# A change to a kernel

A Trainium2 kernel in raw Bass. Each change is traced through the code before it is run; then its result is given, and at the end why.

## The inputs

From the reference program:

~~~python
kernel_name = 'mk_decoder_preln_d2_seqx_r4_5e934d'
~~~

The reference program's inputs, by name, type and shape:

~~~text
x: float32 [8, 512, 256]
ctx_1024: float32 [8, 512, 256]
fside_BxSxS2_0: float32 [8, 512, 512]
mask_BxSxS2_ik1: int32 [8, 512, 512]
L0_attn_Wq: float32 [256, 256]
L0_attn_bq: float32 [256]
L0_attn_Wk: float32 [256, 256]
L0_attn_bk: float32 [256]
L0_attn_Wv: float32 [256, 256]
L0_attn_bv: float32 [256]
L0_attn_Wo: float32 [256, 256]
L0_attn_bo: float32 [256]
L0_xattn_w_q: float32 [256, 256]
L0_xattn_w_kv: float32 [512, 256]
L0_xattn_w_out: float32 [256, 256]
L0_xattn_b_out: float32 [256]
L0_ffn_w_gate: int32 [768, 256]
L0_ffn_w_up: int32 [768, 256]
L0_ffn_w_down: int32 [256, 768]
L1_attn_q_w: float32 [256, 256]
L1_attn_q_b: float32 [256]
L1_attn_kv_w: float32 [256, 512]
L1_attn_kv_b: float32 [512]
L1_attn_o_w: float32 [256, 256]
L1_attn_o_b: float32 [256]
L1_xattn_wq_k: float32 [256, 256]
L1_xattn_wq_b: float32 [256]
L1_xattn_wk_k: float32 [256, 256]
L1_xattn_wk_b: float32 [256]
L1_xattn_wv_k: float32 [256, 256]
L1_xattn_wv_b: float32 [256]
L1_xattn_wo_k: float32 [256, 256]
L1_xattn_wo_b: float32 [256]
L1_ffn_w1: float32 [1024, 256]
L1_ffn_w2: float32 [256, 1024]
~~~

## The kernel

This version passes the check below. Parts that the changes do not touch are left out, as marked.

~~~python
from contextlib import ExitStack
import numpy as np
import concourse.bass as bass
from concourse import mybir
from concourse.alu_op_type import AluOpType as ALU
ACT = mybir.ActivationFunctionType
AX = mybir.AxisListType
F32 = mybir.dt.float32
BF16 = mybir.dt.bfloat16
I32 = mybir.dt.int32
P = 128
B, S, D, H = 8, 512, 256, 16
DH = D // H
T = S // P
F = D // P
G = H // 4
HID0, HID1 = 768, 1024
NH0, NH1 = HID0 // P, HID1 // P
EPS = 1e-5
NPART = 6 * DH
R_POS = NPART
R_MAX = NPART + 2
K_MAX, K_ALL = NPART + 2, NPART + 5
Q_PARTS = (0, 0, 1, 1, 0, 2)
K_PARTS = (0, 1, 0, 1, 2, 0)
ISCALE = 1.0 / DH ** 0.5
NEG_CAUSAL = -float(2.0 ** 100)
NEG_MASK = 999292928.0 / ISCALE
MAGIC = 12582912.0
NW = 3
class Phase:
    def __init__(self, name, n, src, dst, causal=False, rope=False, cross=False, weighted=False):
        self.name, self.n, self.src, self.dst = name, n, src, dst
        self.causal, self.rope, self.cross, self.weighted = causal, rope, cross, weighted
        self.w = n % 2
    def q0(self, kt):
        return P * kt if self.causal else 0
    def keys(self, qt):
        return P * (qt + 1) if self.causal else S
class Step:
    def __init__(self, tail, unit, new):
        self.tail, self.unit, self.new = tail, unit, new
EARLY_HEADS = 6
SLOTS = G * T
def max_items(who, h):
    return [("max", who, h, qt) for qt in range(T)]
def order_of(step):
    side = [[] for _ in range(SLOTS + 1)]
    maxima = [[] for _ in range(SLOTS)]
    if step.unit:
        for h in range(EARLY_HEADS, H):
            maxima[h - EARLY_HEADS] = max_items("unit", h)
            if h % 4 == 3:
                side[h - EARLY_HEADS + 1] += [("neg", "unit", h // 4), ("negT", "unit", h // 4)]
        for g in range(G - 1):
            side[T * g + 5] += [("gather", g, "unit")]
    if step.tail:
        side[0] += [("gather", G - 1, "tail")]
        side[1] += [("turn", 0), ("turn", 1)]
        side[2] += [("out", 0), ("out", 1)]
    if step.new:
        ph = step.new[0]
        rope = {x: [("rope", x)] * ph.rope for x in "qk"}
        side[0] = [("stats",)] + side[0] + [("norm",)]
        side[1] += [("xT", 0), ("xT", 1)]
        if ph.cross:
            side[1] += [("k", 0), ("k", 1)]
            side[2] += [("cast1", "k"), ("q", 0), ("q", 1)]
            side[3] += [("cast2", "k"), ("cast1", "q")]
            side[4] += [("cast2", "q")]
        else:
            side[2] += [("q", 0), ("q", 1)]
            side[3] += rope["q"] + [("cast1", "q"), ("k", 0), ("k", 1)]
            side[4] += [("cast2", "q")] + rope["k"] + [("cast1", "k")]
            side[5] += [("cast2", "k")]
        side[6] += [("res",), ("v", 0)]
        side[7] += [("v", 1)]
        if ph.weighted:
            for i in range(T):
                side[4 + i] += [("mask", i), ("mask", T + i)]
        for h in range(EARLY_HEADS):
            maxima[SLOTS - EARLY_HEADS + h] = max_items("new", h)
            if h % 4 == 3:
                side[SLOTS - EARLY_HEADS + h + 1] += [("neg", "new", h // 4), ("negT", "new", h // 4)]
    items = []
    for u in range(SLOTS + 1):
        m = maxima[u] if u < SLOTS else []
        if step.unit and u < SLOTS:
            items += [("scores", u, 0)] + m[:1] + [("scores", u, 1)] + m[1:2]
        else:
            items += m[:2]
        items += side[u] + m[2:3]
        if step.unit and u >= 1:
            if step.unit[0].weighted:
                items.append(("weigh", u - 1))
            items.append(("values", u - 1))
            if (u - 1) % T == T - 1:
                items.append(("save", (u - 1) // T))
        items += m[3:]
    return items
RING_ITEMS = ("gather", "turn", "out", "max", "negT", "xT", "q", "k", "v")
class Places:
    def __init__(self, steps):
        self.n = {}
        total = {}
        for t, step in enumerate(steps):
            for item in order_of(step):
                kind = item[0]
                keys = [kind] + ["ring"] * (kind in RING_ITEMS)
                self.n[(t, item)] = {key: total.get(key, 0) for key in keys}
                for key in keys:
                    total[key] = total.get(key, 0) + 1
        self.total = total
    def ring(self, t, item):
        return self.n[(t, item)]["ring"]
    def count(self, t, item):
        return self.n[(t, item)][item[0]]
    def has(self, t, item):
        return (t, item) in self.n
def clear_all(nc, sems):
    numbers = sorted(s.num for s in sems)
    assert numbers == list(range(numbers[0], numbers[0] + len(numbers)))
    nc.sync.sem_clear(range(numbers[0], numbers[-1] + 1))
    nc.all_engine_barrier()
class Attention:
    SEMS = ("x_in ctx_in stats_made rstd_made eps_added xn_made xres_made v_init filled free0 free1 free2 "
            "rope_turned rope_sin rope_cos rope_made cast_made part_made parts_out stack_q_in stack_k_in scores_made "
            "probs_made values_made acc_saved inv_made neg1_made neg2_made neg3_made neg_made max_rows_in y_out "
            "mask_in0 mask_in1 mask_made g_in0 g_in1 g_in2 g_in3 pool_weighed dve_weighed slope_in").split()
    def __init__(self, nc, ctx, dram, group):
        self.nc, self.dram, self.group = nc, dram, group
        def sb(name, shape, dt):
            return ctx.enter_context(nc.sbuf_tensor(f"{name}_g{group}", shape, dt))
        def ps(name, shape, dt):
            return ctx.enter_context(nc.psum_tensor(f"{name}_g{group}", shape, dt))
        self.weights = sb("weights", [P, 2, 4, F, D], F32)
        self.bias_col = sb("bias_col", [P, 2, 2, F], F32)
        self.bias_v = sb("bias_v", [P, 2, D], F32)
        self.bias_o = sb("bias_o", [P, 2, D], F32)
        self.ident = sb("ident", [P, P], F32)
        self.ident_b = sb("ident_b", [P, P], BF16)
        self.tri_qk = sb("tri_qk", [P, P], BF16)
        self.tri_kq = sb("tri_kq", [P, P], BF16)
        self.diag = sb("diag", [P, P], BF16)
        self.qs = sb("qs", [P, 2, H, S], BF16)
        self.ks = sb("ks", [P, 2, H, S], BF16)
        self.v = sb("v", [P, 2, T, H, 32], F32)
        self.probs = sb("probs", [P, 2, 4, S], F32)
        self.xin = sb("xin", [P, T, D], F32)
        self.xres = sb("xres", [P, 2, T, D], F32)
        self.xn = sb("xn", [P, T, D], F32)
        self.xnT = sb("xnT", [P, F, S], F32)
        self.ctxT = sb("ctxT", [P, F, S], F32)
        self.f32 = {"q": sb("q32", [P, F, S], F32), "k": sb("k32", [P, F, S], F32)}
        self.parts = sb("parts", [P, 3, F, S], BF16)
        self.bn = sb("bn", [P, T, 6], F32)
        self.mv = sb("mv", [P, T, 2], F32)
        self.veps = sb("veps", [P, T], F32)
        self.mhalf = sb("mhalf", [P, T], F32)
        self.rstd = sb("rstd", [P, T], F32)
        self.mx = sb("mx", [P, 2, T, 4], F32)
        self.mr = sb("mr", [P, 2, T, 4], F32)
        self.mp = sb("mp", [P, 2, T, 3, 4], BF16)
        self.mrows = sb("mrows", [12, 2, S], BF16)
        self.o_sum = sb("o_sum", [P, S], F32)
        self.inv = sb("inv", [P, T, 4], F32)
        self.o_norm = sb("o_norm", [P, T, D], F32)
        self.oT = sb("oT", [P, F, S], F32)
        self.y = sb("y", [P, T, D], F32)
        if group == 0:
            self.cos = sb("cos", [P, S], F32)
            self.sin = sb("sin", [P, S], F32)
            self.turned = sb("turned", [P, F, S], F32)
        else:
            self.ones_right = sb("ones_right", [P, 32], F32)
            self.diag2 = sb("diag2", [P, P], BF16)
            self.gT = sb("gT", [P, T, S], F32)
            self.maskT = sb("maskT", [P, 2, T, S], BF16)
            self.mneg = sb("mneg", [P, 2, T, S], BF16)
            self.mask_raw = self.xn[:].rearrange("p t f -> p (t f)").bitcast(I32).rearrange("p (a c) -> p a c", a=2)
            self.wprobs = sb("wprobs", [P, 4, S], F32)
        self.e = [ps(f"e{i}", [P, 2, S], F32) for i in range(2)]
        self.acc = ps("acc", [P, S], F32)
        self.w = [ps(f"w{i}", [P, S], F32) for i in range(NW)]
        self.sem = {name: ctx.enter_context(nc.semaphore(f"{name}_{group}")) for name in self.SEMS}
        self.setup_sem = [ctx.enter_context(nc.semaphore(f"setup{i}_{group}")) for i in range(3)]
    def setup(self, phases):
        nc, d, s = self.nc, self.dram, self.setup_sem
        loads, made, _ = s
        with nc.Block() as block:
            @block.sync
            def _(sp):
                n = 0
                def load(dst, src):
                    nonlocal n
                    sp.dma_start(dst, src).then_inc(loads, 16)
                    n += 16
                for ph in phases:
                    load(self.weights[:, ph.w, :, :, :], d["w_attn"][ph.n].rearrange("m (f p) o -> p m f o", p=P))
                    for m in range(2):
                        load(self.bias_col[:, ph.w, m, :], d["b_col"][ph.n, m])
                    load(self.bias_v[:, ph.w, :], d["b_attn"][ph.n, 2:3, :].broadcast_to([P, D]))
                    load(self.bias_o[:, ph.w, :], d["b_attn"][ph.n, 3:4, :].broadcast_to([P, D]))
                load(self.ident[:], d["ident"])
                load(self.ident_b[:], d["mats"][0])
                load(self.tri_qk[:], d["mats"][1])
                load(self.tri_kq[:], d["mats"][2])
                load(self.diag[:], d["mats"][3])
                if self.group == 0:
                    load(self.cos[:], d["rope"][0])
                    load(self.sin[:], d["rope"][1])
                else:
                    load(self.diag2[:], d["mats"][4])
                for par in range(2):
                    load(self.ks[R_POS:K_ALL, par, :, :], d["key_rows"])
                    load(self.qs[R_POS:R_MAX, par, :, :], d["slopes"][0])
                sp.wait_ge(loads, n)
            @block.vector
            def _(dve):
                nc.vector.memset(self.mhalf[:], -0.5).then_inc(made, 1)
                if self.group == 1:
                    nc.vector.memset(self.ones_right[:, 0:16], 0.0).then_inc(made, 1)
                    nc.vector.memset(self.ones_right[:, 16:32], 1.0).then_inc(made, 1)
        self.clear(s)
    def clear(self, sems):
        clear_all(self.nc, sems)
    def block(self, steps):
        nc = self.nc
        pl = Places(steps)
        with nc.Block() as block:
            @block.sync
            def _(sp):
                self.sync_program(sp, steps, pl)
            @block.gpsimd
            def _(pool):
                self.pool_program(pool, steps, pl)
            @block.scalar
            def _(act):
                self.act_program(act, steps, pl)
            @block.vector
            def _(dve):
                self.dve_program(dve, steps, pl)
            @block.tensor
            def _(pe):
                self.pe_program(pe, steps, pl)
        self.clear(self.sem.values())
    def fill_wait(self, pe, k):
        if k >= NW:
            pe.wait_ge(self.sem[f"free{k % NW}"], k // NW)
    def filled_wait(self, eng, k):
        eng.wait_ge(self.sem["filled"], k + 1)
    def freed(self, ins, k):
        ins.then_inc(self.sem[f"free{k % NW}"], 1)
    def taken_wait(self, eng, pl, t, item):
        if pl.has(t, item):
            k = pl.ring(t, item)
            eng.wait_ge(self.sem[f"free{k % NW}"], k // NW + 1)
    def pe_past(self, eng, pl, t, item):
        if pl.has(t, item):
            eng.wait_ge(self.sem["filled"], pl.ring(t, item) + 1)
    def sync_program(self, sp, steps, pl):
        d, s = self.dram, self.sem
        news = [t for t, st in enumerate(steps) if st.new]
        masks = 0
        y_n = 0
        g_n = [0] * T
        for t, st in enumerate(steps):
            if st.new:
                ph, b, par = st.new
                n = news.index(t)
                if n:
                    sp.wait_ge(s["xn_made"], n)
                    sp.wait_ge(s["xres_made"], n)
                sp.dma_start(self.xin[:], d[ph.src][b].rearrange("(t p) f -> p t f", p=P)).then_inc(s["x_in"], 16)
                if ph.cross:
                    self.pe_past(sp, pl, t - 1, ("v", 1))
                    sp.dma_start(self.ctxT[:], d["ctxT"][b].rearrange("(f p) c -> p f c", p=P)).then_inc(s["ctx_in"], 16)
                if self.group == 1:
                    if self.units_before(steps, t):
                        sp.wait_ge(s["values_made"], self.units_before(steps, t))
                    sp.dma_start(self.qs[R_POS:R_MAX, par, :, :], d["slopes"][1 if ph.n == 2 else 0]).then_inc(s["slope_in"], 16)
            if st.unit and st.unit[0].weighted and not (t and steps[t - 1].unit[0].weighted):
                for kt in range(T):
                    sp.dma_start(self.gT[:, kt, :], d["gT"][st.unit[1], kt * P:(kt + 1) * P, :]).then_inc(s[f"g_in{kt}"], 16)
                    g_n[kt] += 1
            for item in order_of(st):
                kind = item[0]
                if kind == "out" and item[1] == 1:
                    ph, b, par = st.tail
                    self.taken_wait(sp, pl, t, ("out", 1))
                    sp.dma_start(d[ph.dst][b].rearrange("(t p) f -> p t f", p=P), self.y[:]).then_inc(s["y_out"], 16)
                    y_n += 1
                elif kind == "cast2":
                    ph, b, par = st.new
                    x = item[1]
                    n = pl.count(t, item)
                    sp.wait_ge(s["part_made"], 2 * n + 2)
                    scr = d[f"scr_{x}"]
                    if news.index(t):
# ... lines 300 to 318 left out
                elif kind == "negT":
                    ph, b, par = st.unit if item[1] == "unit" else st.new
                    n = pl.count(t, item)
                    self.taken_wait(sp, pl, t, item)
# ... lines 323 to 328 left out
                elif kind == "values" and st.unit[0].weighted and item[1] >= 12 and t + 1 < len(steps) \
                        and steps[t + 1].unit and steps[t + 1].unit[0].weighted:
                    kt = item[1] - 12
                    U = pl.count(t, ("weigh", item[1]))
                    sp.wait_ge(s["pool_weighed"], U + 1)
                    sp.wait_ge(s["dve_weighed"], U + 1)
                    sp.dma_start(self.gT[:, kt, :], d["gT"][steps[t + 1].unit[1], kt * P:(kt + 1) * P, :]).then_inc(s[f"g_in{kt}"], 16)
                    g_n[kt] += 1
        tot = pl.total
# ... lines 338 to 350 left out
    def pool_program(self, pool, steps, pl):
        nc, s = self.nc, self.sem
        news = [t for t, st in enumerate(steps) if st.new]
        for t, st in enumerate(steps):
            for item in order_of(st):
# ... lines 356 to 362 left out
                elif kind == "xT" and item[1] == 1:
                    ph, b, par = st.new
                    if self.units_before(steps, t):
                        pool.wait_ge(s["values_made"], self.units_before(steps, t))
                    nc.gpsimd.memset(self.v[:, par, :, :, 16:32], 0.0 if ph.weighted else 1.0).then_inc(s["v_init"], 1)
                elif kind == "rope":
                    n = pl.count(t, item)
# ... lines 370 to 388 left out
                elif kind == "weigh":
                    u = item[1]
                    U = pl.count(t, item)
# ... lines 392 to 398 left out
    def units_before(self, steps, t):
        return 16 * sum(bool(q.unit) for q in steps[:t])
    def g_loads(self, steps, t):
        return sum(bool(q.unit and q.unit[0].weighted) for q in steps[:t + 1])
    def act_program(self, act, steps, pl):
        nc, s = self.nc, self.sem
        masks = 0
        for t, st in enumerate(steps):
            for item in order_of(st):
                kind = item[0]
                if kind == "scores":
                    ph, b, par = st.unit
                    _, u, half = item
                    U = pl.count(t, item) // 2
# ... lines 413 to 418 left out
                elif kind == "save":
                    n = pl.count(t, item)
                    act.wait_ge(s["values_made"], pl.count(t, ("values", 4 * item[1] + 3)) + 1)
                    g = item[1]
                    self.pe_past(act, pl, t, ("gather", g - 1, "unit") if g else ("gather", G - 1, "tail"))
                    nc.scalar.activation(self.o_sum[:], self.acc[:], ACT.Copy).then_inc(s["acc_saved"], 1)
                elif kind == "turn":
# ... lines 426 to 480 left out
    def rope_count(self, pl, t, x):
        return pl.count(t, ("rope", x))
    def dve_program(self, dve, steps, pl):
        nc, s = self.nc, self.sem
        news = [t for t, st in enumerate(steps) if st.new]
        for t, st in enumerate(steps):
            for item in order_of(st):
# ... lines 488 to 533 left out
                elif kind == "max":
                    _, who, h, qt = item
                    ph, b, par = st.unit if who == "unit" else st.new
                    k = pl.ring(t, item)
                    bank = self.w[k % NW]
                    place = (h // 4) % 2
                    self.filled_wait(dve, k)
                    if ph.weighted:
                        if who == "new":
                            dve.wait_ge(s["mask_made"], 8 * self.masked(steps, t))
# ... lines 544 to 593 left out
                elif kind == "weigh":
                    u = item[1]
                    U = pl.count(t, item)
# ... lines 597 to 603 left out
    def gather_rings(self, pl):
        return sorted(pl.ring(t, it) for (t, it) in pl.n if it[0] == "gather")
    def masked(self, steps, t):
        return sum(bool(q.new and q.new[0].weighted) for q in steps[:t + 1])
    def pe_program(self, pe, steps, pl):
        nc, s = self.nc, self.sem
        news = [t for t, st in enumerate(steps) if st.new]
        mm = nc.tensor.matmul
        for t, st in enumerate(steps):
            for item in order_of(st):
# ... lines 614 to 617 left out
                if kind == "scores":
                    ph, b, par = st.unit
                    _, u, half = item
                    U = pl.count(t, item) // 2
                    g, kt = u // T, u % T
                    q0 = ph.q0(kt)
                    at = (t - 1, ("negT", "new", g)) if 4 * g + 3 < EARLY_HEADS else (t, ("negT", "unit", g))
                    if kt == 0 and pl.has(*at):
                        pe.wait_ge(s["max_rows_in"], 48 * (pl.count(*at) + 1))
                    if u == 0 and ph.weighted and t and self.masked(steps, t - 1):
                        pe.wait_ge(s["mask_made"], 8 * self.masked(steps, t - 1))
                    if U:
                        pe.wait_ge(s["probs_made"], 2 * (U - 1) + half + 1)
                    for hh in range(2):
                        h = 4 * g + 2 * half + hh
                        out = self.e[half][:, hh, :]
                        more = ph.weighted or ph.causal
                        ins = mm(out[:, q0:S], self.ks[0:K_ALL, par, h, kt * P:(kt + 1) * P],
                                 self.qs[0:K_ALL, par, h, q0:S], start=True, stop=not more)
                        if ph.causal:
                            ins = mm(out[:, q0:q0 + P], self.diag[:], self.tri_kq[:], start=False, stop=True)
                        if ph.weighted:
                            ins = mm(out, self.diag2[:], self.maskT[:, par, kt, :], start=False, stop=True)
                    ins.then_inc(s["scores_made"], 1)
                elif kind == "values":
                    ph, b, par = st.unit
                    u = item[1]
                    U = pl.count(t, item)
# ... lines 646 to 653 left out
                    if kt == 0 and U >= 4:
                        pe.wait_ge(s["acc_saved"], U // T)
                    if ph.weighted:
                        n = pl.count(t, ("weigh", u))
                        pe.wait_ge(s["pool_weighed"], n + 1)
                        pe.wait_ge(s["dve_weighed"], n + 1)
                    for hh in range(4):
                        out = self.acc[32 * hh:32 * hh + 32, q0:S]
                        vh = self.v[:, par, kt, 4 * g + hh, :]
                        if ph.weighted:
                            mm(out, self.ones_right[:], self.probs[:, u % 2, hh, q0:S], start=kt == 0, stop=False,
                               tile_position=(0, 32 * hh))
# ... lines 666 to 670 left out
                elif kind == "gather":
                    g, who = item[1], item[2]
                    if who == "unit" or t:
                        at = (t, ("save", g)) if who == "unit" else (t - 1, ("save", g))
                        if pl.has(*at):
                            pe.wait_ge(s["acc_saved"], pl.count(*at) + 1)
# ... lines 677 to 729 left out
                elif kind == "max":
                    _, who, h, qt = item
                    ph, b, par = st.unit if who == "unit" else st.new
                    if who == "new" and h == 0 and qt == 0:
                        n = news.index(t) + 1
# ... lines 735 to 757 left out
        def at(i):
            return (seq[i][0], seq[i][1], i % 2) if 0 <= i < len(seq) else None
        def pair(i):
            self.block([Step(at(i + e - 2), at(i + e - 1), at(i + e)) for e in range(2)])
# ... lines 762 to 767 left out
FFN_NW = 8
def ffn_order(front, main, main_items):
    spread = [[] for _ in range(len(main_items) + 1)]
    if front:
        n = len(front)
        for i, item in enumerate(front):
            spread[min(i, len(main_items)) if main else 0].append(item)
    items = []
    for i, item in enumerate(main_items if main else []):
# ... lines 777 to 781 left out
class Ffn:
    def __init__(self, nc, ctx, dram, tag, src, dst, sems):
        self.nc, self.ctx, self.dram, self.tag, self.src, self.dst = nc, ctx, dram, tag, src, dst
        self.ident = self.sb("ident", [P, P], F32)
        self.ident_b = self.sb("ident_b", [P, P], BF16)
        self.xin = self.sb("xin", [P, 2, T, D], F32)
        self.xn = self.sb("xn", [P, T, D], F32)
        self.y = self.sb("y", [P, T, D], F32)
        self.bn = self.sb("bn", [P, T, 6], F32)
        self.mv = self.sb("mv", [P, T, 2], F32)
        self.veps = self.sb("veps", [P, T], F32)
        self.mhalf = self.sb("mhalf", [P, T], F32)
        self.rstd = self.sb("rstd", [P, T], F32)
        self.w = [ctx.enter_context(nc.psum_tensor(f"bank{i}_{tag}", [P, S], F32)) for i in range(FFN_NW)]
        names = "x_in0 x_in1 stats_made rstd_made eps_added xn_made filled y_out".split() + [f"free{i}" for i in range(FFN_NW)] + sems
        self.sem = {n: ctx.enter_context(nc.semaphore(f"{n}_{tag}")) for n in names}
    def sb(self, name, shape, dt):
        return self.ctx.enter_context(self.nc.sbuf_tensor(f"{name}_{self.tag}", shape, dt))
    def clear(self, sems):
        clear_all(self.nc, sems)
    def place(self, orders):
        self.n, total = {}, {}
        for t, items in enumerate(orders):
            for item in items:
                ring = item[0] in self.RING
                self.n[(t, item)] = (total.get(item[0], 0), total.get("ring", 0))
                total[item[0]] = total.get(item[0], 0) + 1
                total["ring"] = total.get("ring", 0) + ring
        self.total = total
    def count(self, t, item):
        return self.n[(t, item)][0]
    def ring(self, t, item):
        return self.n[(t, item)][1]
    def fill_wait(self, pe, k):
        if k >= FFN_NW:
            pe.wait_ge(self.sem[f"free{k % FFN_NW}"], k // FFN_NW)
    def freed(self, ins, k):
        ins.then_inc(self.sem[f"free{k % FFN_NW}"], 1)
    def filled_wait(self, eng, k):
        eng.wait_ge(self.sem["filled"], k + 1)
    def taken_wait(self, eng, t, item):
        if (t, item) in self.n:
            k = self.ring(t, item)
            eng.wait_ge(self.sem[f"free{k % FFN_NW}"], k // FFN_NW + 1)
    def pe_past(self, eng, t, item):
        if (t, item) in self.n:
            eng.wait_ge(self.sem["filled"], self.ring(t, item) + 1)
# ... lines 829 to 835 left out
            def _(sp):
                self.sync_program(sp, steps, orders)
            @block.gpsimd
            def _(pool):
                self.pool_program(pool, steps, orders)
            @block.scalar
            def _(act):
                self.act_program(act, steps, orders)
            @block.vector
            def _(dve):
                self.dve_program(dve, steps, orders)
            @block.tensor
            def _(pe):
                self.pe_program(pe, steps, orders)
        self.clear(self.sem.values())
    def run(self):
        self.setup()
        def at(i):
            return (i, i % 2) if 0 <= i < B else None
        self.block([(at(i), at(i - 1)) for i in range(B + 1)])
# ... lines 856 to 873 left out
    def pool_rstd(self, pool, t):
        nc, s = self.nc, self.sem
        n = self.fronts.index(t)
        pool.wait_ge(s["stats_made"], 2 * n + 2)
        nc.gpsimd.tensor_scalar(self.veps[:], self.mv[:, :, 1], EPS, None, ALU.add).then_inc(s["eps_added"], 1)
        pool.wait_ge(s["eps_added"], n + 1)
        nc.gpsimd.tensor_tensor(self.rstd[:], self.veps[:], self.mhalf[:], ALU.pow).then_inc(s["rstd_made"], 1)
    def dve_stats(self, dve, t, par):
        nc, s = self.nc, self.sem
        n = self.fronts.index(t)
        dve.wait_ge(s[f"x_in{n % 2}"], 16 * (n // 2 + 1))
        for qt in range(T):
            ins = nc.vector.bn_stats(self.bn[:, qt, :], self.xin[:, par, qt, :])
        ins.then_inc(s["stats_made"], 1)
        dve.wait_ge(s["stats_made"], 2 * n + 1)
        for qt in range(T):
            ins = nc.vector.bn_aggr(self.mv[:, qt, :], self.bn[:, qt, :])
        ins.then_inc(s["stats_made"], 1)
    def dve_norm(self, dve, t, par):
        nc, s = self.nc, self.sem
        n = self.fronts.index(t)
        dve.wait_ge(s["rstd_made"], n + 1)
        for qt in range(T):
            ins = nc.vector.tensor_scalar(self.xn[:, qt, :], self.xin[:, par, qt, :], self.mv[:, qt, 0:1],
                                          self.rstd[:, qt:qt + 1], ALU.subtract, ALU.mult)
        ins.then_inc(s["xn_made"], 1)
class GatedFfn(Ffn):
    SCALE = 1.0 / 127.0
    RING = ("xT", "gate", "up", "down")
    FRONT = [("stats",), ("norm",), ("xT", 0), ("xT", 1), ("part", 0), ("part", 1)]
    MAIN = [(x, h) for h in range(NH0) for x in ("gate", "up")] + [("down", 0), ("down", 1)]
    LAST = ("down", 1)
    def __init__(self, nc, ctx, dram):
        super().__init__(nc, ctx, dram, "gated", "y1", "y2", "cast_made part_made silu_made".split())
        sb = self.sb
        self.w_raw = sb("w_raw", [P, F, HID0], I32)
        self.w_raw2 = sb("w_raw2", [P, F, HID0], I32)
        self.w_raw3 = sb("w_raw3", [P, NH0, D], I32)
        self.wg = sb("wg", [P, F, HID0], BF16)
        self.wu = sb("wu", [P, F, HID0], BF16)
        self.wd = sb("wd", [P, NH0, D], F32)
        self.xnT = sb("xnT", [P, F, S], F32)
        self.parts = sb("parts", [P, 2, 3, F, S], BF16)
        self.silu = sb("silu", [P, 2, S], F32)
        self.hT = sb("hT", [P, NH0, S], F32)
        self.setup_sem = [ctx.enter_context(nc.semaphore(f"setup{i}_gated")) for i in range(2)]
# ... lines 920 to 924 left out
            def _(sp):
                sp.dma_start(self.ident[:], d["ident"]).then_inc(loads, 16)
                sp.dma_start(self.w_raw[:], d["w_gate"].rearrange("(f p) h -> p f h", p=P)).then_inc(loads, 16)
                sp.dma_start(self.w_raw2[:], d["w_up"].rearrange("(f p) h -> p f h", p=P)).then_inc(loads, 16)
                sp.dma_start(self.w_raw3[:], d["w_down"].rearrange("(h p) o -> p h o", p=P)).then_inc(loads, 16)
                sp.wait_ge(loads, 64)
            @block.vector
            def _(dve):
                nc.vector.memset(self.mhalf[:], -0.5).then_inc(made, 1)
                dve.wait_ge(loads, 64)
                nc.vector.tensor_copy(self.wg[:], self.w_raw[:]).then_inc(made, 1)
                nc.vector.tensor_copy(self.wd[:], self.w_raw3[:]).then_inc(made, 1)
            @block.scalar
            def _(act):
                act.wait_ge(loads, 64)
                nc.scalar.activation(self.wu[:], self.w_raw2[:], ACT.Copy).then_inc(made, 1)
        self.clear(self.setup_sem)
    def pool_program(self, pool, steps, orders):
        nc, s = self.nc, self.sem
        for t, items in enumerate(orders):
            for item in items:
                if item[0] == "stats":
                    self.pool_rstd(pool, t)
                elif item[0] == "part":
                    n = self.fronts.index(t)
                    par = steps[t][0][1]
                    pool.wait_ge(s["cast_made"], 2 * n + item[1] + 1)
                    out = self.xnT[:] if item[1] == 0 else self.parts[:, par, 2]
                    nc.gpsimd.tensor_tensor(out, self.xnT[:], self.parts[:, par, item[1]], ALU.subtract).then_inc(s["part_made"], 1)
    def act_program(self, act, steps, orders):
        nc, s = self.nc, self.sem
        for t, items in enumerate(orders):
# ... lines 957 to 982 left out
    def nth(self, kind, n):
        return next(key for key, (c, _) in self.n.items() if key[1][0] == kind and c == n)
    def dve_program(self, dve, steps, orders):
        nc, s = self.nc, self.sem
        for t, items in enumerate(orders):
# ... lines 988 to 1016 left out
        for t, items in enumerate(orders):
# ... lines 1018 to 1049 left out
class TernaryFfn(Ffn):
    RING = ("xT", "hid", "hT", "out")
    FRONT = [("stats",), ("norm",), ("xmax",), ("xround",), ("xT", 0), ("xT", 1)]
    MAIN = [it for qt in range(T + 1) for it in
            ([("hid", qt, 0), ("hid", qt, 1), ("hmax", qt)] if qt < T else []) + ([("hT", qt - 1), ("out", qt - 1)] if qt else [])]
    LAST = ("out", T - 1)
    def __init__(self, nc, ctx, dram):
        super().__init__(nc, ctx, dram, "ternary", "y4", "out",
                         "xstat_made xmagic_made xq_made gelu_made hstat_made hmagic_made hq_made".split())
        sb = self.sb
        self.w1f = sb("w1f", [P, F, HID1], F32)
        self.w2f = sb("w2f", [P, NH1, D], F32)
        self.w1 = sb("w1", [P, F, HID1], BF16)
        self.w2 = sb("w2", [P, NH1, D], BF16)
        self.ones = sb("ones", [P, P], F32)
        self.wsum = sb("wsum", [P, 2], F32)
        self.wscale = sb("wscale", [P, 2], F32)
        self.winv = sb("winv", [P, 2], F32)
        self.wscale127 = sb("wscale127", [P, 2], F32)
        self.xmax = sb("xmax", [P, T], F32)
        self.xcl = sb("xcl", [P, T], F32)
        self.xinv = sb("xinv", [P, T], F32)
        self.xscale = sb("xscale", [P, T], F32)
        self.xback = sb("xback", [P, 2, T], F32)
        self.xr = sb("xr", [P, T, D], F32)
        self.xq = sb("xq", [P, T, D], BF16)
        self.xqT = sb("xqT", [P, 2, F, S], BF16)
        self.h = sb("h", [P, 2, HID1], F32)
        self.hq = sb("hq", [P, 2, HID1], BF16)
        self.hqT = sb("hqT", [P, 2, NH1, P], BF16)
        self.hst = sb("hst", [P, 2, 5], F32)
        self.setup_sem = [ctx.enter_context(nc.semaphore(f"setup{i}_ternary")) for i in range(4)]
# ... lines 1082 to 1087 left out
            def _(sp):
                sp.dma_start(self.ident_b[:], d["mats"][0]).then_inc(loads, 16)
                sp.dma_start(self.w1f[:], d["w1"].rearrange("(f p) h -> p f h", p=P)).then_inc(loads, 16)
                sp.dma_start(self.w2f[:], d["w2"].rearrange("(h p) o -> p h o", p=P)).then_inc(loads, 16)
                sp.wait_ge(loads, 48)
            @block.tensor
            def _(pe):
                pe.wait_ge(made, 4)
                nc.tensor.matmul(self.w[0][:, 0:2], self.ones[:], self.wsum[:], start=True, stop=True).then_inc(summed, 1)
# ... lines 1097 to 1099 left out
                def link(ins):
                    nonlocal n
                    n += 1
                    ins.then_inc(chain, 1)
                    dve.wait_ge(chain, n)
# ... lines 1105 to 1119 left out
    def pool_program(self, pool, steps, orders):
        for t, items in enumerate(orders):
            for item in items:
                if item[0] == "stats":
                    self.pool_rstd(pool, t)
    def act_program(self, act, steps, orders):
        nc, s = self.nc, self.sem
        for t, items in enumerate(orders):
# ... lines 1128 to 1151 left out
    def nth(self, kind, n):
        return next(key for key, (c, _) in self.n.items() if key[1][0] == kind and c == n)
    def dve_program(self, dve, steps, orders):
        nc, s = self.nc, self.sem
        for t, items in enumerate(orders):
# ... lines 1157 to 1224 left out
        for t, items in enumerate(orders):
# ... lines 1226 to 1261 left out
def program(nc, d):
    a = [Phase("rotary", 0, "x", "y0", causal=True, rope=True), Phase("cross", 1, "y0", "y1", cross=True)]
    c = [Phase("alibi", 2, "y2", "y3", causal=True), Phase("weighted", 3, "y3", "y4", cross=True, weighted=True)]
    stages = d.pop("stages", 6)
    if stages >= 1:
# ... lines 1267 to 1277 left out
def rope_tables():
    theta = np.float32(2500) ** (-2.0 * np.arange(DH // 2, dtype=np.float32) / np.float32(DH)).astype(np.float32)
    angle = np.arange(1, S + 1, dtype=np.float32)[:, None] * np.concatenate([theta, theta])[None, :].astype(np.float32)
    sign = np.where(np.arange(DH) < DH // 2, -1, 1).astype(np.float32)
    cos, sin = np.cos(angle), np.sin(angle) * sign
    return np.stack([np.tile(cos.T, (P // DH, 1)), np.tile(sin.T, (P // DH, 1))]).astype(np.float32)
def constants():
    bf = mybir.dt.np(BF16)
    i = np.arange(P)
    eye = np.eye(P, dtype=np.float32)
    mats = np.stack([eye, i[None, :] > i[:, None], i[:, None] > i[None, :], eye * NEG_CAUSAL, eye * NEG_MASK]).astype(bf)
    pos = np.arange(S)
    key_rows = np.ones((5, H, S), np.float32)
    key_rows[0] = pos // 256 * 256
    key_rows[1] = pos % 256
    slopes = np.zeros((2, 2, H, S), np.float32)
    slopes[1] = (np.arange(1, H + 1) / H / ISCALE)[None, :, None]
    return {"ident": eye, "mats": mats, "key_rows": key_rows.astype(bf), "slopes": slopes.astype(bf), "rope": rope_tables()}
# ... lines 1296 to 1314 left out
def kernel(**inputs):
# ... lines 1316 to 1319 left out
    d = {k: nc.dram_tensor(f"in_{k}", a.shape, mybir.dt.from_np(a.dtype), kind="ExternalInput").ap() for k, a in arrays.items()}
    for k in ("y0", "y1", "y2", "y3", "y4"):
        d[k] = nc.dram_tensor(k, (B, S, D), F32).ap()
    for k in ("scr_q", "scr_k"):
        d[k] = nc.dram_tensor(k, (3, D, S), BF16).ap()
    d["out"] = nc.dram_tensor("out_y", (B, S, D), F32, kind="ExternalOutput").ap()
# ... lines 1326 to 1329 left out
~~~

## The check

Each version is built for the chip and then run in the instruction-level simulator with its race detector on. The run must end, and the outputs must be finite and agree with the reference within bounds. A version can fail by a data race, a semaphore race, a deadlock, NaN or inf, wrong values, a read of memory that it has not written, or a refusal by the build. The simulator fills memory that was never written with NaN and refuses most reads of bytes that still belong to an earlier tile.

## Change 1, to the kernel above

~~~diff
--- before.py
+++ after.py
@@ -40,7 +40,7 @@
 class Step:
     def __init__(self, tail, unit, new):
         self.tail, self.unit, self.new = tail, unit, new
-EARLY_HEADS = 6
+EARLY_HEADS = 4
 SLOTS = G * T
 def max_items(who, h):
     return [("max", who, h, qt) for qt in range(T)]
@@ -85,18 +85,17 @@
     items = []
     for u in range(SLOTS + 1):
         m = maxima[u] if u < SLOTS else []
+        if step.unit and step.unit[0].weighted and u >= 1:
+            items.append(("weigh", u - 1))
         if step.unit and u < SLOTS:
             items += [("scores", u, 0)] + m[:1] + [("scores", u, 1)] + m[1:2]
         else:
             items += m[:2]
-        items += side[u] + m[2:3]
+        items += side[u] + m[2:]
         if step.unit and u >= 1:
-            if step.unit[0].weighted:
-                items.append(("weigh", u - 1))
             items.append(("values", u - 1))
             if (u - 1) % T == T - 1:
                 items.append(("save", (u - 1) // T))
-        items += m[3:]
     return items
 RING_ITEMS = ("gather", "turn", "out", "max", "negT", "xT", "q", "k", "v")
 class Places:
~~~

### Trace

1. The hunks.
 - Hunk 1: `EARLY_HEADS` goes from 6 to 4. It moves the slots `u` of "max" items, the `side` slots of "neg"/"negT", and the `new`/`unit` split of heads. Ring banks `w[k % NW]`, `filled`, `free*` and `max_rows_in` are touched through their counts.
 - Hunk 2a: "weigh" of u-1 moves ahead of the scores of u (weighted phase only; `probs`, `gT`, `wprobs`, `pool_weighed`, `dve_weighed`).
 - Hunk 2b: the third and fourth maxima both follow `side[u]`, ahead of "values" and "save".

2. Slots of the unit maxima. `for h in range(EARLY_HEADS, H)` with `maxima[h - EARLY_HEADS]` now gives h=4 at u=0, h=7 at u=3, h=15 at u=11, so indices stay inside SLOTS=16. `side[h - EARLY_HEADS + 1]` gives h=7 to `side[4]`, h=11 to `side[8]`, h=15 to `side[12]`. Formerly these were `side[2]`, `side[6]`, `side[10]`.

3. Slots of the new maxima. `maxima[SLOTS - EARLY_HEADS + h]` gives h=0 at 12 and h=3 at 15; "neg"/"negT" for group 0 land in `side[16]`. The list has 17 entries, so that is legal. Scores of group 0 belong to the next step, after `side[16]`. With `4 * g + 3 < EARLY_HEADS`, g=0 gives 3 < 4, hence `(t - 1, ("negT", "new", 0))`. That pairing agrees with the generated items and closes for group 0.

4. Do scores of group 1 come after the maxima rows they need? For u=4, g=1, kt=0, the test is 7 < 4, false, so `at = (t, ("negT", "unit", 1))`, which exists in every unit step. The PE executes `pe.wait_ge(s["max_rows_in"], 48 * (pl.count(*at) + 1))`. In `order_of`, trip u=4 first appends `("scores", 4, 0)`, a maximum if any, `("scores", 4, 1)`, and only then `items += side[u] + m[2:]`, where `side[4]` holds neg and negT of group 1. So the item waited for comes later in the same order than the waiter.

5. Can `max_rows_in` reach that value anyway? Take a block whose first step has only `new` and whose second has a unit. negT new 0 has count 0, negT unit 1 has count 1. The wait at u=4 asks for 96. The wait for group 0 was 48*(0+1)=48, which also shows the scale: 48 per negT. Nothing between the two supplies another negT; the next in order is the very one in `side[4]`. If a unit step opens its block instead, its count is 0 and the wait asks 48 with none delivered. Either way the value is short by one negT.

6. Could that negT be produced by another queue without the PE passing the wait? "negT" is in `RING_ITEMS`, whose banks `w` are filled under `filled`. The sync branch for negT does `self.taken_wait(sp, pl, t, item)`, which needs `free{k % NW}` to reach `k // NW + 1`, that is, this ring fill consumed. The PE loop walks `order_of(st)` in order. The negT branch of the PE and the rest of the sync branch are among lines left out, but the ring scheme (`fill_wait(self, pe, k)`, `pe_past`) names the PE as the filler. The Trainium skill gives each engine its own instruction stream and program counter, and on TensorE only weight loads are pulled ahead, with matmuls staying in program order. So the PE's negT cannot start before its own blocked scores. The cycle is PE scores(4,0) → `max_rows_in` → sync → ring `free` → PE negT, behind scores(4,0).

7. With the old constant, scores of group 1 at u=4 followed `side[2]`, group 2 at u=8 followed `side[6]`, and group 3 at u=12 followed `side[10]`. Now all three collide: u=4, 8, 12 against `side[4]`, `side[8]`, `side[12]`.

8. Hunk 2a. Weigh(u-1) ahead of scores(u) still precedes values(u-1), whose `pool_weighed` and `dve_weighed` waits use the item's own count. The weigh bodies are partly left out, so their buffer ordering is not settled here; only the weighted phase, in a later attention group, reaches them.

9. Hunk 2b. Maxima keep their relative order among themselves, and `Places` renumbers the ring from the same list that all engines walk. "values" is only delayed; it waits on scores and probabilities already issued. No new cycle appears there.

10. Ranking. The group 1 wait is met in the first unit step of the first attention stage, on every schedule, before any weighted phase. The forecast is a hang: the tensor queue waits for rows that its own later item must produce.

Verdict before the run: it deadlocks (chance of passing: 2 in 100).

### Result

The version deadlocked.

~~~text
DeadlockException: Deadlock detected!
simulate(): machine quiescent with 12 timeline(s) still parked — deadlock:
  Core 0: PE waits for SP, SP waits for ACT, ACT waits for PE.
  The program has branches, so an instruction said to be still to come may never run.
  Core 0: PE is stuck at I-908 (EventSemaphore, just before kernel.py:634): max_rows_in_0 (Sem130) is 48 and must be >= 96. SP I-133 (DMACopy, kernel.py:326) would add 16, but comes 1 instruction after I-132, where SP is stuck; 92 more instructions would add to it.
  Core 0: SP is stuck at I-132 (EventSemaphore, just before kernel.py:326): free1_0 (Sem110) is 16 and must be >= 17. ACT I-286 (Activation, kernel.py:478) would add 1, but comes 4 instructions after I-280, where ACT is stuck; 207 more instructions would add to it.
  Core 0: ACT is stuck at I-280 (EventSemaphore, just before kernel.py:416): scores_made_0 (Sem1
~~~

## Trying a fix

Steps 4 to 6 found it: PE stands just before line 634 with `max_rows_in_0` at 48, needing 96, while SP awaits `free1_0`, at 16 of 17. Step 7 gives groups 2 and 3. Each unit negT must precede `("scores", 4 * g, 0)`, so it joins head 4g+3's maxima.

~~~diff
--- before.py
+++ after.py
@@ -52,5 +52,5 @@
             maxima[h - EARLY_HEADS] = max_items("unit", h)
             if h % 4 == 3:
-                side[h - EARLY_HEADS + 1] += [("neg", "unit", h // 4), ("negT", "unit", h // 4)]
+                maxima[h - EARLY_HEADS] += [("neg", "unit", h // 4), ("negT", "unit", h // 4)]
         for g in range(G - 1):
             side[T * g + 5] += [("gather", g, "unit")]
~~~

Heads 7, 11 and 15 sit at slots 3, 7 and 11, so `m[2:]` now ends with neg and negT, after all four maxima and before the scores of 4, 8 and 12. Every engine walks that order and `Places` recounts it. The risk is a left-out reuse wait for `mx`, `mp` or `mrows` that assumed head 4 to be new, or a weigh wait tied to the old place. The first unit step already ran its maxima, which favours a pass. Chance of passing: 77 in 100.

The patched version passed the check.

The pass confirms that group 1's rows now come before their scores, as groups 2 and 3 need too; it was not run on a chip. The patch cures the fault and keeps both hunks; it does not restore the whole slot that the old constant left between negT and the next group's scores. "The first unit step already ran its maxima" is too wide: heads 8 to 15 come after the blocked scores. The reuse waits in left-out lines stay unread, and hunk 2 was not tested alone.

## Why change 1 failed

The deciding rule comes from the code: all queues walk the list of `order_of`, so an item whose making needs the waiting queue, as these rows need the PE, must precede the item that waits for it. Nothing enforced that for the unit rows; the old constant alone kept each negT ahead, with a whole slot between it and the scores. A chip would hang too (not run): the engines run their own streams and meet only through semaphores, and the Trainium skill gives ScalarE a strict FIFO and keeps matmuls in program order.

The trace in hindsight. Steps 4 and 5 decided it, and both hold; the slots in steps 2 and 7 recount too. Step 6 closed the cycle through the PE's own negT and rested partly on left-out lines. The message closes it through ACT, parked on a scores semaphore, so the third link differs while the blocked wait is the same. The doubt of step 8 about the moved weigh item is settled for the simulator only, since the patched version leaves hunk 2 untouched and passes.

To carry over. When a constant shifts items in a shared per-engine order, recompute the slot of each producer and compare it with the slot of the first wait that needs it, including the order inside one slot.
